# A change to a kernel

A Trainium2 kernel in Tile. Each change is traced through the code before it is run; then its result is given, and at the end why.

## The inputs

From the reference program:

~~~python
kernel_name = 'mk_prb_d1_jaxref_r8_c0c512'
~~~

The reference program's inputs, by name, type and shape:

~~~text
L0_attn_hidden_states: float32 [2, 512, 512]
L0_attn_qkv_w: float32 [12288, 512]
L0_attn_out_w: float32 [512, 4096]
L0_attn_gate_w: float32 [4096, 512]
L0_attn_norm_w: float32 [4096]
L0_ffn_W_base: float32 [512, 512]
L0_ffn_b_base: float32 [512]
L0_ffn_W_router: float32 [8, 512]
L0_ffn_A: float32 [8, 16, 512]
L0_ffn_B: float32 [8, 512, 16]
~~~

## The kernel

This version passes the check below.

~~~python
from contextlib import ExitStack
import numpy as np
import concourse.bass as bass
import concourse.tile as tile
from concourse import mybir
from concourse._compat import with_exitstack
from concourse.masks import make_identity
F32 = mybir.dt.float32
AF = mybir.ActivationFunctionType
ALU = mybir.AluOpType
AX = mybir.AxisListType
PSUM = bass.MemoryType.PSUM
DRAM = bass.MemoryType.DRAM
P = 128
B, S, HID = 2, 512, 512
H, D = 32, 128
KC = HID // P
TB = S // P
NT = B * TB
HG = 4
NG = H // HG
NP = H // 2
NE, R = 8, 16
ER = NE * R
SCALING = 32 / R
EPS = 1e-5
LOWEST = -3.0e38
SLOPE = (1 / 2 ** (8 / H)) ** (np.arange(H) + 1.0) * (1.0 - 1 / (32 - 1 + 1e-5) + 1e-5)
BLOCK_DECAY = [float(x) for x in np.exp(-SLOPE * P).astype(np.float32)]
@with_exitstack
def attn_moe_kernel(ctx: ExitStack, tc: tile.TileContext, x, qk_w, v_w, gate_w, out_w, norm_w,
                    decay, base_w, base_b, router_a_w, lora_b, out):
    nc = tc.nc
    def pool(name, space=None, bufs=1):
        kw = {"space": space} if space is not None else {}
        return ctx.enter_context(tc.tile_pool(name=name, bufs=bufs, **kw))
    keep = pool("keep")
    dram = pool("dram", DRAM)
    gated_pool = pool("gated_pool")
    wts = pool("wts")
    ps = pool("ps", PSUM)
    banks = {"ch": 4, "sc": 2, "at": 2}
    def bank(tag):
        return ps.tile([P, 512], F32, tag=tag, name=f"ps_{tag}", bufs=banks[tag])
    def mm(o, lhsT, rhs, start, stop):
        nc.tensor.matmul(o, lhsT, rhs, start=start, stop=stop)
    ssq = [keep.tile([P, S], F32, tag=f"ssq{b}", name=f"ssq{b}") for b in range(B)]
    ident = keep.tile([P, P], F32, tag="ident", name="ident")
    ones = keep.tile([P, 1], F32, tag="ones", name="ones")
    nw = keep.tile([P, H], F32, tag="nw", name="nw")
    xnT = [wts.tile([P, KC, S], F32, tag=f"xnT{b}", name=f"xnT{b}") for b in range(B)]
    xsum = [wts.tile([P, 2, S], F32, tag=f"xsum{i}", name=f"xsum{i}") for i in range(4)]
    g_kept = [dram.tile([P, 2, 2, B, S // 2], F32, tag=f"g_kept{p}", name=f"g_kept{p}") for p in range(NP)]
    x_kept = dram.tile([P, NT, HID], F32, tag="x_kept", name="x_kept")
    def inv_sqrt(sp, mean_sq, n, name, scale=None):
        a = sp.tile([P, n], F32, tag=f"{name}a", name=f"{name}a")
        y = sp.tile([P, n], F32, tag=f"{name}y", name=f"{name}y")
        z = sp.tile([P, n], F32, tag=f"{name}z", name=f"{name}z")
        if scale is None:
            nc.vector.tensor_scalar_add(a, mean_sq, EPS)
        else:
            nc.vector.tensor_scalar(a, mean_sq, scale, EPS, ALU.mult, ALU.add)
        nc.scalar.activation(z, a, AF.Sqrt)
        nc.vector.reciprocal(y, z)
        nc.vector.tensor_tensor(z, y, y, ALU.mult)
        nc.vector.tensor_tensor(z, z, a, ALU.mult)
        nc.vector.tensor_scalar(z, z, -0.5, 1.5, ALU.mult, ALU.add)
        nc.vector.tensor_tensor(y, y, z, ALU.mult)
        return y
    units, masks = {}, {}
    def load_unit(name):
        kind, i = name
        w = wts.tile([P, 2, KC, P], F32, tag="w", name="w", bufs=6)
        if kind == "qk":
            nc.sync.dma_start(w, qk_w[i])
        elif kind == "g":
            for j in range(2):
                nc.sync.dma_start(w[:, j], gate_w[2 * i + j])
        else:
            for j in range(2):
                g, h = divmod(2 * i + j, HG)
                nc.sync.dma_start(w[:, j], v_w[g][:, :, h * D : (h + 1) * D])
        s = wts.tile([P, 4, 2, P], F32, tag="ws", name="ws", bufs=3)
        a11, a12, a21, a22 = w[:, 0, 0:2], w[:, 0, 2:4], w[:, 1, 0:2], w[:, 1, 2:4]
        nc.gpsimd.tensor_tensor(s[:, 0], a21, a22, ALU.add)
        nc.gpsimd.tensor_tensor(s[:, 1], s[:, 0], a11, ALU.subtract)
        nc.gpsimd.tensor_tensor(s[:, 2], a11, a21, ALU.subtract)
        nc.gpsimd.tensor_tensor(s[:, 3], a12, s[:, 1], ALU.subtract)
        units[name] = w, s
    def unit_names(p):
        return [("qk", 2 * p), ("v", p), ("g", p), ("qk", 2 * p + 1)] if p < NP else []
    def load_pair(p):
        if p >= NP:
            return
        for j in range(2):
            m = wts.tile([P, 2, P], F32, tag="mask", name="mask", bufs=4)
            nc.sync.dma_start(m[:, 0, :], decay[2 * p + j][:, :P])
            nc.sync.dma_start(m[:, 1, :], decay[2 * p + j][P - 1, P : 2 * P].partition_broadcast(P))
            masks[2 * p + j] = m
    with tc.tile_pool(name="setup", bufs=1) as sp:
        x_sb = [sp.tile([P, HID], F32, tag=f"x{t}", name=f"x{t}") for t in range(NT)]
        make_identity(nc, ident)
        nc.gpsimd.memset(ones, 1.0)
        wra = sp.tile([P, KC, NE + ER], F32, tag="wra", name="wra")
        wbase = sp.tile([P, KC, HID], F32, tag="wbase", name="wbase")
        wlb = sp.tile([P, HID], F32, tag="wlb", name="wlb")
        bias = sp.tile([P, HID], F32, tag="bias", name="bias")
        for t in range(NT):
            nc.sync.dma_start(x_sb[t], x[t * P : (t + 1) * P, :])
            if t == 2:
                nc.sync.dma_start(wra, router_a_w)
        nc.sync.dma_start(wbase, base_w)
        nc.sync.dma_start(bias, base_b.partition_broadcast(P))
        nc.sync.dma_start(wlb, lora_b)
        for name in unit_names(0):
            load_unit(name)
        nc.sync.dma_start(nw, norm_w)
        nc.gpsimd.tensor_scalar(nw, nw, 0.5, None, ALU.mult)
        load_pair(0)
        def base(t):
            b, tt = divmod(t, TB)
            bp = bank("ch")
            for c in range(KC):
                mm(bp, xnT[b][:, c, tt * P : (tt + 1) * P], wbase[:, c, :], c == 0, c == KC - 1)
            nc.vector.tensor_tensor(x_sb[t], x_sb[t], bp, ALU.add)
        lg = sp.tile([P, NT, NE], F32, tag="lg", name="lg")
        hl = sp.tile([P, NT, NE, R], F32, tag="hl", name="hl")
        stats = sp.tile([P, NT, 6], F32, tag="stats", name="stats")
        mv = sp.tile([P, NT, 2], F32, tag="mv", name="mv")
        for g, ts in enumerate(((0,), (1, 2), (3, 4, 5), (6, 7))):
            for t in ts:
                nc.vector.bn_stats(stats[:, t, :], x_sb[t])
                nc.vector.bn_aggr(mv[:, t, :], stats[:, t, :])
            rstd = inv_sqrt(sp, mv[:, ts[0] : ts[-1] + 1, 1], len(ts), f"ln{g}")
            for i, t in enumerate(ts):
                b, tt = divmod(t, TB)
                xn = sp.tile([P, HID], F32, tag="xn", name="xn", bufs=4)
                nc.vector.tensor_scalar(xn, x_sb[t], mv[:, t, 0:1], rstd[:, i : i + 1],
                                        ALU.subtract, ALU.mult)
                tp = bank("ch")
                for c in range(KC):
                    nc.tensor.transpose(tp[:, c * P : (c + 1) * P], xn[:, c * P : (c + 1) * P], ident)
                nc.scalar.copy(xnT[b][:, :, tt * P : (tt + 1) * P],
                               tp.rearrange("p (c s) -> p c s", c=KC))
                ra = bank("sc")
                for c in range(KC):
                    mm(ra[:, : NE + ER], xnT[b][:, c, tt * P : (tt + 1) * P], wra[:, c, :],
                       c == 0, c == KC - 1)
                nc.scalar.copy(lg[:, t, :], ra[:, :NE])
                nc.scalar.copy(hl[:, t].rearrange("p e r -> p (e r)"), ra[:, NE : NE + ER])
                if t > 2:
                    base(t - 3)
        for t in range(NT - 3, NT):
            base(t)
        prio = sp.tile([P, NT, NE], F32, tag="prio", name="prio")
        for e in range(NE):
            nc.gpsimd.memset(prio[:, :, e : e + 1], float(NE - e))
        def small(name, shape):
            return sp.tile(shape, F32, tag=name, name=name)
        def wide(v):
            return v.unsqueeze(2).to_broadcast([P, NT, NE])
        def largest(lg_, n):
            m, c, hit = small(f"m{n}", [P, NT]), small(f"c{n}", [P, NT]), small(f"hit{n}", [P, NT, NE])
            nc.vector.tensor_reduce(m, lg_, AX.X, ALU.max)
            nc.vector.tensor_tensor(hit, lg_, wide(m), ALU.is_equal)
            nc.vector.tensor_tensor(hit, hit, prio, ALU.mult)
            nc.vector.tensor_reduce(c, hit, AX.X, ALU.max)
            nc.vector.tensor_tensor(hit, hit, wide(c), ALU.is_equal)
            return m, hit
        m1, hit1 = largest(lg, 1)
        lg2 = small("lg2", [P, NT, NE])
        nc.vector.scalar_tensor_tensor(lg2, hit1, LOWEST, lg, ALU.mult, ALU.add)
        m2, hit2 = largest(lg2, 2)
        e2, w1, w2 = (small(n, [P, NT]) for n in ("e2", "w1", "w2"))
        nc.vector.tensor_tensor(e2, m2, m1, ALU.subtract)
        nc.scalar.activation(e2, e2, AF.Exp)
        nc.vector.tensor_scalar_add(w1, e2, 1.0)
        nc.vector.reciprocal(w1, w1)
        nc.vector.tensor_scalar_mul(w1, w1, SCALING)
        nc.vector.tensor_tensor(w2, w1, e2, ALU.mult)
        nc.vector.tensor_tensor(hit1, hit1, wide(w1), ALU.mult)
        nc.vector.tensor_tensor(hit2, hit2, wide(w2), ALU.mult)
        nc.vector.tensor_tensor(hit1, hit1, hit2, ALU.add)
        nc.vector.tensor_tensor(hl.rearrange("p t e r -> p (t e) r"),
                                hl.rearrange("p t e r -> p (t e) r"),
                                hit1.rearrange("p t e -> p (t e)").unsqueeze(2).to_broadcast([P, NT * NE, R]),
                                ALU.mult)
        b11, b12, b21, b22 = xnT[0][:, 0:2], xnT[1][:, 0:2], xnT[0][:, 2:4], xnT[1][:, 2:4]
        nc.vector.tensor_tensor(xsum[0], b12, b11, ALU.subtract)
        nc.vector.tensor_tensor(xsum[1], b22, xsum[0], ALU.subtract)
        nc.vector.tensor_tensor(xsum[2], b22, b12, ALU.subtract)
        nc.vector.tensor_tensor(xsum[3], b21, xsum[1], ALU.subtract)
        for t in range(NT):
            nc.gpsimd.tensor_tensor(x_sb[t], x_sb[t], bias, ALU.add)
        for q in range(NT // 4):
            tp = bank("ch")
            for i in range(4):
                nc.tensor.transpose(tp[:, i * P : (i + 1) * P],
                                    hl[:, q * 4 + i].rearrange("p e r -> p (e r)"), ident)
            hT = sp.tile([P, 4 * P], F32, tag="hT", name="hT", bufs=2)
            nc.scalar.copy(hT, tp)
            for i in range(4):
                t = q * 4 + i
                lp = bank("ch")
                mm(lp, hT[:, i * P : (i + 1) * P], wlb, True, True)
                nc.vector.tensor_tensor(x_sb[t], x_sb[t], lp, ALU.add)
                nc.sync.dma_start(x_kept[:, t, :], x_sb[t])
    first_phase = ctx.enter_context(ExitStack())
    work = first_phase.enter_context(tc.tile_pool(name="work", bufs=1))
    qT, kT, v_sb, gate = {}, {}, {}, {}
    rms = {}
    def tmp(tag, bufs):
        return work.tile([P, S], F32, tag=tag, name=tag, bufs=bufs)
    def product(o, a, b, first, flip):
        def step(o_, lhsT, rhs, start, stop):
            nc.tensor.matmul(o_, lhsT, rhs, start=start, stop=stop, skip_group_check=True)
        if not flip:
            for c in range(2):
                step(o, a[:, c, :], b[:, c, :], first and c == 0, c == 1)
            return
        for i in range(TB):
            for c in range(2):
                step(o[:, i * P : (i + 1) * P], b[:, c, i * P : (i + 1) * P], a[:, c, :],
                     first and i == 0 and c == 0, c == 1)
    def unit(name):
        kind, n = name
        w, s = units.pop(name)
        t1, t2, t3, t4 = xsum
        flip = kind == "v"
        def done(f, b, c):
            if kind == "qk":
                to, tag = ((qT, "q"), (kT, "k"))[f]
                to[n, b] = tmp(tag, 6)
                nc.scalar.activation(to[n, b], c, AF.Silu)
            elif kind == "v":
                v_sb[2 * n + f, b] = tmp("v", 8)
                nc.scalar.activation(v_sb[2 * n + f, b], c, AF.Silu)
            else:
                gate[2 * n + f, b] = tmp("gate", 6)
                nc.scalar.activation(gate[2 * n + f, b], c, AF.Tanh, scale=0.5)
        def add(tag, bufs, p, t):
            o = tmp(tag, bufs)
            nc.vector.tensor_tensor(o, p, t, ALU.add)
            return o
        b11, b12, b21, b22 = xnT[0][:, 0:2], xnT[1][:, 0:2], xnT[0][:, 2:4], xnT[1][:, 2:4]
        pa = bank("ch")
        product(pa, w[:, 0, 0:2], b11, True, flip)
        p1 = tmp("p1", 1)
        nc.scalar.copy(p1, pa)
        yield
        pb = bank("ch")
        product(pb, s[:, 1], t2, True, flip)
        u2 = add("u2", 2, pb, p1)
        yield
        pc = bank("ch")
        product(pc, s[:, 0], t1, True, flip)
        u4 = add("u4", 1, pc, u2)
        yield
        pd = bank("ch")
        product(pd, s[:, 2], t3, True, flip)
        done(1, 1, add("c", 3, pd, u4))
        yield
        product(pa, w[:, 0, 2:4], b21, False, flip)
        done(0, 0, pa)
        yield
        product(pc, s[:, 3], b22, False, flip)
        done(0, 1, add("c", 3, pc, u2))
        yield
        product(pd, w[:, 1, 2:4], t4, False, flip)
        done(1, 0, add("c", 3, pd, u2))
        yield
    def attend(head, b):
        q, k, v = qT.pop((head, b)), kT.pop((head, b)), v_sb.pop((head, b))
        mask = masks[head]
        pk = bank("sc")
        for j in range(TB - 1):
            nc.tensor.transpose(pk[:, j * P : (j + 1) * P], k[:, j * P : (j + 1) * P], ident)
        kd = work.tile([P, TB - 1, P], F32, tag="kd", name="kd", bufs=2)
        nc.scalar.activation(kd.rearrange("p j d -> p (j d)"), pk[:, : (TB - 1) * P], AF.Copy,
                             scale=mask[:, 0, P - 1 : P])
        pc = bank("sc")
        for j in range(TB):
            mm(pc[:, j * P : (j + 1) * P], k[:, j * P : (j + 1) * P], q[:, j * P : (j + 1) * P], True, True)
        sc = work.tile([P, TB, P], F32, tag="scores", name="scores", bufs=2)
        nc.vector.tensor_tensor(sc, pc.rearrange("p (j n) -> p j n", j=TB),
                                mask[:, 0, :].unsqueeze(1).to_broadcast([P, TB, P]), ALU.mult)
        qd = work.tile([P, TB - 1, P], F32, tag="qd", name="qd", bufs=2)
        nc.gpsimd.tensor_tensor(qd, q[:, P:].rearrange("p (j n) -> p j n", j=TB - 1),
                                mask[:, 1, :].unsqueeze(1).to_broadcast([P, TB - 1, P]), ALU.mult)
        yield
        pu = bank("sc")
        for j in range(TB - 1):
            mm(pu[:, j * P : (j + 1) * P], kd[:, j, :], v[:, j * P : (j + 1) * P], True, True)
        state = work.tile([P, TB - 1, D], F32, tag="state", name="state", bufs=2)
        nc.vector.tensor_copy(state[:, 0, :], pu[:, :P])
        for j in range(1, TB - 1):
            nc.vector.scalar_tensor_tensor(state[:, j, :], state[:, j - 1, :], BLOCK_DECAY[head],
                                           pu[:, j * P : (j + 1) * P], ALU.mult, ALU.add)
        yield
        pa = bank("at")
        for j in range(TB):
            o = pa[:, j * P : (j + 1) * P]
            mm(o, v[:, j * P : (j + 1) * P], sc[:, j, :], True, j == 0)
            if j:
                mm(o, state[:, j - 1, :], qd[:, j - 1, :], False, True)
        if head == 0:
            nc.scalar.activation(ssq[b], pa, AF.Square)
        else:
            sq = tmp("sq", 2)
            nc.scalar.activation(sq, pa, AF.Square)
            nc.gpsimd.tensor_tensor(ssq[b], ssq[b], sq, ALU.add)
        gT = tmp("gT", 3)
        nc.vector.scalar_tensor_tensor(gT, gate.pop((head, b)), 1.0, pa, ALU.add, ALU.mult)
        nc.sync.dma_start(g_kept[head // 2][:, :, head % 2, b, :], gT.rearrange("p (f s) -> p f s", f=2))
        yield
    def projections(p):
        after = unit_names(p + 1)
        for i, name in enumerate(unit_names(p)):
            for j, _ in enumerate(unit(name)):
                if j == 0 and after:
                    load_unit(after[i])
                yield
    for _ in projections(0):
        pass
    HT, HO = S // 2, HID // 2
    w_o, gated, gsum, wsum = {}, {}, {}, {}
    FIRST, LAST = (1, 6, 5, 7), (2, 3, 4)
    def load_out_w(p, where, tag, bufs=None):
        g, h = divmod(2 * p, HG)
        w = where.tile([P, 2, HID], F32, tag=tag, name="wo", bufs=bufs)
        nc.sync.dma_start(w, out_w[g][:, h : h + 2, :])
        for j in range(2):
            nc.scalar.activation(w[:, j, :], w[:, j, :], AF.Copy, scale=nw[:, 2 * p + j : 2 * p + j + 1])
        w_o[p] = w
    def load_gated(f, p):
        gated[f, p] = gated_pool.tile([P, 2, B, HT], F32, tag="gated", name="gated", bufs=4)
        nc.sync.dma_start(gated[f, p], g_kept[p][:, f])
    def operands(f, p):
        a = gated[f, p]
        s = gsum[f, p] = gated_pool.tile([P, 4, HT], F32, tag="gsum", name="gsum", bufs=3)
        nc.vector.tensor_tensor(s[:, 0], a[:, 0, 1], a[:, 1, 1], ALU.add)
        nc.vector.tensor_tensor(s[:, 1], s[:, 0], a[:, 0, 0], ALU.subtract)
        nc.vector.tensor_tensor(s[:, 2], a[:, 0, 0], a[:, 0, 1], ALU.subtract)
        nc.vector.tensor_tensor(s[:, 3], a[:, 1, 0], s[:, 1], ALU.subtract)
        w = w_o[p]
        b11, b12, b21, b22 = w[:, 0, :HO], w[:, 0, HO:], w[:, 1, :HO], w[:, 1, HO:]
        t = wsum[f, p] = wts.tile([P, 4, HO], F32, tag="ws", name="wsum", bufs=3)
        nc.gpsimd.tensor_tensor(t[:, 0], b12, b11, ALU.subtract)
        nc.gpsimd.tensor_tensor(t[:, 1], b22, t[:, 0], ALU.subtract)
        nc.gpsimd.tensor_tensor(t[:, 2], b22, b12, ALU.subtract)
        nc.gpsimd.tensor_tensor(t[:, 3], b21, t[:, 1], ALU.subtract)
    def out_product(f, p, n, sums):
        a, s, w, t = gated[f, p], gsum[f, p], w_o[p], wsum[f, p]
        l, r = {1: (a[:, 0, 0], w[:, 0, :HO]), 2: (a[:, 1, 0], w[:, 1, :HO]), 3: (s[:, 3], w[:, 1, HO:]),
                4: (a[:, 1, 1], t[:, 3]), 5: (s[:, 0], t[:, 0]), 6: (s[:, 1], t[:, 1]),
                7: (s[:, 2], t[:, 2])}[n]
        for i in range(2):
            nc.tensor.matmul(sums[n][:, i * HO : (i + 1) * HO], l[:, i * P : (i + 1) * P], r,
                             start=p == 0 and i == 0, stop=p == NP - 1, skip_group_check=True)
    EARLY = 3
    sums = [{}, {}]
    for p in range(NP):
        load_pair(p + 1)
        mine = projections(p + 1)
        if p == NP - 2:
            for i in range(2):
                load_out_w(i, wts, "w", 6)
            for i in range(EARLY):
                load_gated(0, i)
        if p == NP - 1:
            for i in range(2, 6):
                load_out_w(i, wts, "w", 6)
            for n in FIRST:
                sums[0][n] = bank("ch")
            for i in range(EARLY):
                operands(0, i)
            early = iter([(i, n) for i in range(EARLY) for n in FIRST])
        gap = 0
        for head, b in ((2 * p, 0), (2 * p + 1, 0), (2 * p, 1), (2 * p + 1, 1)):
            for _ in attend(head, b):
                for _ in range(2 + (gap % 3 == 0)):
                    next(mine, None)
                if p == NP - 1:
                    out_product(0, *next(early), sums[0])
                gap += 1
        for _ in mine:
            pass
    first_phase.close()
    late = pool("late")
    pr = bank("at")
    sums[0][2], sums[0][3], sums[0][4] = bank("sc"), bank("sc"), bank("at")
    load_gated(0, EARLY)
    for i in range(EARLY):
        for n in LAST:
            out_product(0, i, n, sums[0])
        if i == 0:
            rms = []
            for b in range(B):
                for tt in range(TB):
                    mm(pr[:, b * TB + tt : b * TB + tt + 1], ssq[b][:, tt * P : (tt + 1) * P], ones, True, True)
            rms = inv_sqrt(late, pr[:, : B * TB], B * TB, "rms", 1.0 / (H * D))
    x_back = late.tile([P, NT, HID], F32, tag="x_back", name="x_back")
    todo = [(0, p) for p in range(EARLY, NP)] + [(1, p) for p in range(NP)]
    HELD = 3
    def finish(f, n, b, half, u, v):
        y = late.tile([P, 2, HO], F32, tag=f"y{n}", name=f"y{n}")
        for i in range(2):
            t = b * TB + 2 * f + i
            nc.vector.scalar_tensor_tensor(y[:, i], u[:, i * HO : (i + 1) * HO], rms[:, t : t + 1],
                                           x_back[:, t, half * HO : (half + 1) * HO], ALU.mult, ALU.add)
        for i in range(2):
            t = b * TB + 2 * f + i
            nc.vector.scalar_tensor_tensor(y[:, i], v[:, i * HO : (i + 1) * HO], rms[:, t : t + 1],
                                           y[:, i], ALU.mult, ALU.add)
            nc.sync.dma_start(out[t * P : (t + 1) * P, half * HO : (half + 1) * HO], y[:, i])
    def whole(n):
        return late.tile([P, 2 * HO], F32, tag=n, name=n)
    def first_results(f):
        m = sums[f]
        p1, p5, u2, u3, u4 = (whole(n) for n in ("p1", "p5", "u2", "u3", "u4"))
        nc.scalar.copy(p1, m[1])
        nc.vector.tensor_tensor(u2, m[6], p1, ALU.add)
        nc.scalar.copy(p5, m[5])
        nc.vector.tensor_tensor(u3, m[7], u2, ALU.add)
        nc.vector.tensor_tensor(u4, u2, p5, ALU.add)
        return p1, p5, u3, u4
    for i, (f, p) in enumerate(todo):
        if i + 1 < len(todo):
            load_gated(*todo[i + 1])
        if f == 0:
            if 6 <= p + 2 < NP:
                load_out_w(p + 2, late, f"wo{p + 2}")
            if p == NP // 2:
                nc.sync.dma_start(x_back, x_kept)
        if (f, p) == (1, 0):
            sums[1][1] = bank("at")
            for n in (6, 5, 7):
                sums[1][n] = bank("ch")
            sums[1][2], sums[1][3], sums[1][4] = bank("sc"), bank("sc"), bank("ch")
        operands(f, p)
        for n in FIRST + (LAST if f == 0 or p < NP - HELD else ()):
            out_product(f, p, n, sums[f])
        if (f, p) == (0, NP - 1):
            p1, p5, u3, u4 = first_results(0)
            finish(0, 1, 0, 0, p1, sums[0][2])
            finish(0, 2, 0, 1, u4, sums[0][3])
            finish(0, 3, 1, 0, u3, sums[0][4])
            finish(0, 4, 1, 1, u3, p5)
    for n in LAST:
        for p in range(NP - HELD, NP):
            out_product(1, p, n, sums[1])
        if n == 2:
            p1, p5, u3, u4 = first_results(1)
            finish(1, 4, 1, 1, u3, p5)
            finish(1, 1, 0, 0, p1, sums[1][2])
        else:
            finish(1, n, *((0, 1, u4) if n == 3 else (1, 0, u3)), sums[1][n])
def _decay():
    base = 1.0 / 2.0 ** (8.0 / H)
    slope = base ** (np.arange(H) + 1.0) * (1.0 - 1 / (32 - 1 + 1e-5) + 1e-5)
    dist = np.arange(S)[None, :] - np.arange(P)[:, None]
    table = np.where(dist >= 0, np.exp(-slope[:, None, None] * np.maximum(dist, 0)), 0.0)
    return table.astype(np.float32)
def _chunked(w):
    return w.reshape(w.shape[0], KC, P).transpose(2, 1, 0)
def kernel(**inputs):
    import concourse.bacc as bacc
    from concourse.bass_utils import run_bass_kernel_spmd
    a = {n.removeprefix("L0_"): np.asarray(v) for n, v in inputs.items()}
    qkv = a["attn_qkv_w"].reshape(H, 3, D, KC, P)
    router_a = np.concatenate([a["ffn_W_router"], a["ffn_A"].reshape(ER, HID)], axis=0)
    laid = {
        "x": a["attn_hidden_states"].reshape(B * S, HID),
        "qk_w": qkv[:, :2].transpose(0, 4, 1, 3, 2),
        "v_w": qkv[:, 2].reshape(NG, HG, D, KC, P).transpose(0, 4, 3, 1, 2).reshape(NG, P, KC, HG * D),
        "gate_w": a["attn_gate_w"].reshape(H, D, KC, P).transpose(0, 3, 2, 1),
        "out_w": a["attn_out_w"].reshape(HID, NG, HG, D).transpose(1, 3, 2, 0),
        "norm_w": a["attn_norm_w"].reshape(H, D).transpose(1, 0),
        "decay": _decay(),
        "base_w": _chunked(a["ffn_W_base"]),
        "base_b": a["ffn_b_base"],
        "router_a_w": _chunked(router_a),
        "lora_b": a["ffn_B"].transpose(0, 2, 1).reshape(ER, HID),
    }
    nc = bacc.Bacc("TRN2", target_bir_lowering=False, num_devices=1)
    arrays, args = {}, []
    for name, v in laid.items():
        v = np.ascontiguousarray(v)
        arrays[f"in_{name}"] = v
        args.append(nc.dram_tensor(f"in_{name}", v.shape, mybir.dt.from_np(v.dtype), kind="ExternalInput").ap())
    args.append(nc.dram_tensor("out_0", (B * S, HID), F32, kind="ExternalOutput").ap())
    with tile.TileContext(nc) as tc:
        attn_moe_kernel(tc, *args)
    r = run_bass_kernel_spmd(nc, [arrays], core_ids=[0])
    return r.results[0]["out_0"].reshape(B, S, HID)
~~~

## The check

Each version is built for the chip and then run in the instruction-level simulator with its race detector on. The run must end, and the outputs must be finite and agree with the reference within bounds. A version can fail by a data race, a semaphore race, a deadlock, NaN or inf, wrong values, a read of memory that it has not written, or a refusal by the build. The simulator fills memory that was never written with NaN and refuses most reads of bytes that still belong to an earlier tile. Tile gives a tile its slot at its first write; tiles of one tag take their slots in the order in which the code first writes them, while other ready work may be reordered; a deadlock over slots is found when the kernel is built. The race detector takes semaphore waits and drains, with what follows from them, as order. Queue order serves between TensorE's matmuls and transposes, except in the row-tile case below; on another engine it does not order a compute instruction's write after an earlier compute instruction's read, whatever the distance. It also counts as data races, when nothing orders them, two engines on one PSUM bank and 32-partition quadrant, reads included; two matmuls from different row tiles of one tiling mode into one bank and quadrant; and two Pool instructions in which different Q7 cores both read or both write the same 16 partitions, the cores being counted from each operand's start partition. A wait on an engine's compute instruction covers its earlier compute instructions. Most reads of SBUF or PSUM bytes last written under another tensor's name are refused, padding included.

## Change 1, to the kernel above

~~~diff
--- before.py
+++ after.py
@@ -36,10 +36,11 @@
         return ctx.enter_context(tc.tile_pool(name=name, bufs=bufs, **kw))
     keep = pool("keep")
     dram = pool("dram", DRAM)
-    gated_pool = pool("gated_pool")
     wts = pool("wts")
-    ps = pool("ps", PSUM)
-    banks = {"ch": 4, "sc": 2, "at": 2}
+    phase_a = ctx.enter_context(ExitStack())
+    ps = phase_a.enter_context(tc.tile_pool(name="ps_a", bufs=1, space=PSUM))
+    seeded = [ps.tile([P, 512], F32, tag=f"sd{i}", name=f"sd{i}") for i in range(4)]
+    banks = {"fr": 3, "ra": 1}
     def bank(tag):
         return ps.tile([P, 512], F32, tag=tag, name=f"ps_{tag}", bufs=banks[tag])
     def mm(o, lhsT, rhs, start, stop):
@@ -51,6 +52,8 @@
     xnT = [wts.tile([P, KC, S], F32, tag=f"xnT{b}", name=f"xnT{b}") for b in range(B)]
     xsum = [wts.tile([P, 2, S], F32, tag=f"xsum{i}", name=f"xsum{i}") for i in range(4)]
     g_kept = [dram.tile([P, 2, 2, B, S // 2], F32, tag=f"g_kept{p}", name=f"g_kept{p}") for p in range(NP)]
+    v_kept, gate_kept = ([dram.tile([P, 2, HG, B, S], F32, tag=f"{n}_kept{i}", name=f"{n}_kept{i}")
+                          for i in range(NG // 2)] for n in ("v", "gate"))
     x_kept = dram.tile([P, NT, HID], F32, tag="x_kept", name="x_kept")
     def inv_sqrt(sp, mean_sq, n, name, scale=None):
         a = sp.tile([P, n], F32, tag=f"{name}a", name=f"{name}a")
@@ -68,27 +71,18 @@
         nc.vector.tensor_tensor(y, y, z, ALU.mult)
         return y
     units, masks = {}, {}
-    def load_unit(name):
-        kind, i = name
-        w = wts.tile([P, 2, KC, P], F32, tag="w", name="w", bufs=6)
-        if kind == "qk":
-            nc.sync.dma_start(w, qk_w[i])
-        elif kind == "g":
-            for j in range(2):
-                nc.sync.dma_start(w[:, j], gate_w[2 * i + j])
-        else:
-            for j in range(2):
-                g, h = divmod(2 * i + j, HG)
-                nc.sync.dma_start(w[:, j], v_w[g][:, :, h * D : (h + 1) * D])
-        s = wts.tile([P, 4, 2, P], F32, tag="ws", name="ws", bufs=3)
+    wts_of = [wts, wts]
+    def load_unit(i):
+        where = wts_of[i // 2 % 2]
+        w = where.tile([P, 2, KC, P], F32, tag="w", name="w", bufs=2)
+        nc.sync.dma_start(w, qk_w[i])
+        s = where.tile([P, 4, 2, P], F32, tag="ws", name="ws", bufs=2)
         a11, a12, a21, a22 = w[:, 0, 0:2], w[:, 0, 2:4], w[:, 1, 0:2], w[:, 1, 2:4]
         nc.gpsimd.tensor_tensor(s[:, 0], a21, a22, ALU.add)
         nc.gpsimd.tensor_tensor(s[:, 1], s[:, 0], a11, ALU.subtract)
         nc.gpsimd.tensor_tensor(s[:, 2], a11, a21, ALU.subtract)
         nc.gpsimd.tensor_tensor(s[:, 3], a12, s[:, 1], ALU.subtract)
-        units[name] = w, s
-    def unit_names(p):
-        return [("qk", 2 * p), ("v", p), ("g", p), ("qk", 2 * p + 1)] if p < NP else []
+        units[i] = w, s
     def load_pair(p):
         if p >= NP:
             return
@@ -97,6 +91,55 @@
             nc.sync.dma_start(m[:, 0, :], decay[2 * p + j][:, :P])
             nc.sync.dma_start(m[:, 1, :], decay[2 * p + j][P - 1, P : 2 * P].partition_broadcast(P))
             masks[2 * p + j] = m
+    aw = phase_a.enter_context(tc.tile_pool(name="aw", bufs=1))
+    NSET = 2 * (NG // 2)
+    raws, sums2, operand = {}, {}, {}
+    def load_set(n):
+        s_, kind = divmod(n, 2)
+        r = raws[n] = aw.tile([P, 2, HG * KC * P], F32, tag="raw", name="raw", bufs=2)
+        for u in range(2):
+            if kind == 0:
+                nc.sync.dma_start(r[:, u].rearrange("p (k f) -> p k f", k=KC), v_w[2 * s_ + u])
+            else:
+                for f in range(HG):
+                    nc.sync.dma_start(r[:, u, f * KC * P : (f + 1) * KC * P].rearrange("p (k d) -> p k d", k=KC),
+                                      gate_w[8 * s_ + 4 * u + f])
+    def raw_block(n, fo, ko):
+        if n % 2 == 0:
+            v = raws[n].rearrange("p u (ko ki fo y) -> p u ko ki fo y", ko=2, ki=2, fo=2)
+            return v[:, :, ko, :, fo, :]
+        v = raws[n].rearrange("p u (fo fi ko y) -> p u fo fi ko y", fo=2, fi=2, ko=2)
+        return v[:, :, fo, :, ko, :]
+    def inner(n, block, fi, ki):
+        x_, y_ = (ki, fi) if n % 2 == 0 else (fi, ki)
+        return block[:, :, x_, y_ * P : (y_ + 1) * P]
+    def encode(n, q):
+        def outer(k, a, b, op):
+            t = sums2[n, k] = aw.tile([P, 2, 2, 256], F32, tag="s", name="s", bufs=5)
+            nc.gpsimd.tensor_tensor(t, a, b, op)
+        if q == 6:
+            outer(1, raw_block(n, 1, 0), raw_block(n, 1, 1), ALU.add)
+            outer(2, sums2[n, 1], raw_block(n, 0, 0), ALU.subtract)
+        elif q == 7:
+            outer(3, raw_block(n, 0, 0), raw_block(n, 1, 0), ALU.subtract)
+        elif q == 3:
+            outer(4, raw_block(n, 0, 1), sums2[n, 2], ALU.subtract)
+        block = {1: lambda: raw_block(n, 0, 0), 2: lambda: raw_block(n, 0, 1), 3: lambda: sums2[n, 4],
+                 4: lambda: raw_block(n, 1, 1), 5: lambda: sums2[n, 1], 6: lambda: sums2[n, 2],
+                 7: lambda: sums2[n, 3]}[q]()
+        a11, a12, a21, a22 = (inner(n, block, i, j) for i in range(2) for j in range(2))
+        e = aw.tile([P, 4, 2, P], F32, tag="e", name="e", bufs=3)
+        nc.gpsimd.tensor_tensor(e[:, 0], a21, a22, ALU.add)
+        nc.gpsimd.tensor_tensor(e[:, 1], e[:, 0], a11, ALU.subtract)
+        nc.gpsimd.tensor_tensor(e[:, 2], a11, a21, ALU.subtract)
+        nc.gpsimd.tensor_tensor(e[:, 3], a12, e[:, 1], ALU.subtract)
+        operand[n, q] = {1: a11, 2: a12, 3: e[:, 3], 4: a22, 5: e[:, 0], 6: e[:, 1], 7: e[:, 2]}
+    rounds = []
+    for n in range(NSET):
+        start = {0: [(0, 1), (1, 1), (0, 6)], 1: [(1, 6), (0, 4)]}.get(n, [(n, 1), (n - 1, 4), (n, 6)])
+        rounds += start + [(n, q) for q in (2, 5, 7, 3)]
+    rounds.append((NSET - 1, 4))
+    xt = [aw.tile([P, 4, S // 2], F32, tag=f"xt{q}", name=f"xt{q}") for q in range(1, 8)]
     with tc.tile_pool(name="setup", bufs=1) as sp:
         x_sb = [sp.tile([P, HID], F32, tag=f"x{t}", name=f"x{t}") for t in range(NT)]
         make_identity(nc, ident)
@@ -112,14 +155,15 @@
         nc.sync.dma_start(wbase, base_w)
         nc.sync.dma_start(bias, base_b.partition_broadcast(P))
         nc.sync.dma_start(wlb, lora_b)
-        for name in unit_names(0):
-            load_unit(name)
+        load_set(0)
         nc.sync.dma_start(nw, norm_w)
+        load_set(1)
+        for i in range(2):
+            encode(*rounds[i])
         nc.gpsimd.tensor_scalar(nw, nw, 0.5, None, ALU.mult)
-        load_pair(0)
         def base(t):
             b, tt = divmod(t, TB)
-            bp = bank("ch")
+            bp = seeded[t % 4]
             for c in range(KC):
                 mm(bp, xnT[b][:, c, tt * P : (tt + 1) * P], wbase[:, c, :], c == 0, c == KC - 1)
             nc.vector.tensor_tensor(x_sb[t], x_sb[t], bp, ALU.add)
@@ -137,12 +181,12 @@
                 xn = sp.tile([P, HID], F32, tag="xn", name="xn", bufs=4)
                 nc.vector.tensor_scalar(xn, x_sb[t], mv[:, t, 0:1], rstd[:, i : i + 1],
                                         ALU.subtract, ALU.mult)
-                tp = bank("ch")
+                tp = bank("fr")
                 for c in range(KC):
                     nc.tensor.transpose(tp[:, c * P : (c + 1) * P], xn[:, c * P : (c + 1) * P], ident)
                 nc.scalar.copy(xnT[b][:, :, tt * P : (tt + 1) * P],
                                tp.rearrange("p (c s) -> p c s", c=KC))
-                ra = bank("sc")
+                ra = bank("ra")
                 for c in range(KC):
                     mm(ra[:, : NE + ER], xnT[b][:, c, tt * P : (tt + 1) * P], wra[:, c, :],
                        c == 0, c == KC - 1)
@@ -190,10 +234,19 @@
         nc.vector.tensor_tensor(xsum[1], b22, xsum[0], ALU.subtract)
         nc.vector.tensor_tensor(xsum[2], b22, b12, ALU.subtract)
         nc.vector.tensor_tensor(xsum[3], b21, xsum[1], ALU.subtract)
+        xo = dict(zip(range(1, 8), (b11, b21, b22, xsum[3], xsum[0], xsum[1], xsum[2])))
+        HB = S // 2
+        for q in (1, 6, 2, 5, 7, 3, 4):
+            i11, i12, i21, i22 = (xo[q][:, c, j * HB : (j + 1) * HB] for c in range(2) for j in range(2))
+            t = xt[q - 1]
+            nc.vector.tensor_tensor(t[:, 0], i12, i11, ALU.subtract)
+            nc.vector.tensor_tensor(t[:, 1], i22, t[:, 0], ALU.subtract)
+            nc.vector.tensor_tensor(t[:, 2], i22, i12, ALU.subtract)
+            nc.vector.tensor_tensor(t[:, 3], i21, t[:, 1], ALU.subtract)
         for t in range(NT):
             nc.gpsimd.tensor_tensor(x_sb[t], x_sb[t], bias, ALU.add)
         for q in range(NT // 4):
-            tp = bank("ch")
+            tp = bank("fr")
             for i in range(4):
                 nc.tensor.transpose(tp[:, i * P : (i + 1) * P],
                                     hl[:, q * 4 + i].rearrange("p e r -> p (e r)"), ident)
@@ -201,74 +254,178 @@
             nc.scalar.copy(hT, tp)
             for i in range(4):
                 t = q * 4 + i
-                lp = bank("ch")
+                lp = seeded[i]
                 mm(lp, hT[:, i * P : (i + 1) * P], wlb, True, True)
                 nc.vector.tensor_tensor(x_sb[t], x_sb[t], lp, ALU.add)
                 nc.sync.dma_start(x_kept[:, t, :], x_sb[t])
+    aw2 = phase_a.enter_context(tc.tile_pool(name="aw2", bufs=1))
+    turn = iter(range(10000))
+    state_of = {}
+    outer_sums = {}
+    def seed_bank():
+        return seeded[next(turn) % 4]
+    def temp(tag, bufs=2):
+        return aw2.tile([P, 512], F32, tag=tag, name=tag, bufs=bufs)
+    def inner_product(o, r, i, first):
+        n, q = rounds[r]
+        a = operand[n, q][i]
+        x_ = {1: xo[q][:, 0, :HB], 2: xo[q][:, 1, :HB], 3: xo[q][:, 1, HB:], 4: xt[q - 1][:, 3],
+              5: xt[q - 1][:, 0], 6: xt[q - 1][:, 1], 7: xt[q - 1][:, 2]}[i]
+        for u in range(2):
+            if n % 2 == 0:
+                for j in range(2):
+                    nc.tensor.matmul(o[:, (2 * u + j) * P : (2 * u + j + 1) * P], x_[:, j * P : (j + 1) * P],
+                                     a[:, u], start=first and u == 0 and j == 0, stop=True,
+                                     skip_group_check=True)
+            else:
+                nc.tensor.matmul(o[:, u * HB : (u + 1) * HB], a[:, u], x_, start=first and u == 0, stop=True,
+                                 skip_group_check=True)
+    ADDED = {1: [(None, "x1")], 6: [("x1", "u2")], 5: [("u2", "u4")], 7: [("u2", "u3"), ("u4", (1, 1))],
+             2: [("x1", (0, 0))], 3: [("u4", (0, 1))], 4: [("u3", (1, 0))]}
+    def result(n, fo, to, ij, v):
+        s_, kind = divmod(n, 2)
+        fi, ti = divmod(ij, 2)
+        if kind == 0:
+            nc.scalar.activation(v, v, AF.Silu)
+        else:
+            nc.scalar.activation(v, v, AF.Tanh, scale=0.5)
+        kept = (v_kept, gate_kept)[kind][s_]
+        nc.sync.dma_start(kept[:, :, 2 * fo + fi, to, ti * HB : (ti + 1) * HB],
+                          v.rearrange("p (u y) -> p u y", u=2))
+    def after(r, i):
+        n, q = rounds[r]
+        st = state_of[r]
+        adds = ADDED[q]
+        one = len(adds) == 1 and adds[0][0] is not None
+        def out_of(ij, v, more=None, c=None):
+            for src, to in adds:
+                if isinstance(to, str):
+                    o = outer_sums[n, to][:, ij]
+                else:
+                    o = temp("z", 6)
+                if more is not None and (src is None or one):
+                    nc.vector.tensor_tensor(o, v, more, ALU.add)
+                elif src is None:
+                    nc.scalar.copy(o, v)
+                else:
+                    nc.vector.tensor_tensor(o, v, outer_sums[n, src][:, ij], ALU.add)
+                if not isinstance(to, str):
+                    result(n, *to, ij, o)
+        def summed(v, more):
+            if len(adds) == 1:
+                return v, more
+            c = temp("c")
+            nc.vector.tensor_tensor(c, v, more, ALU.add)
+            return c, None
+        def taken(tag, v, ij):
+            o = temp(tag)
+            if one:
+                nc.vector.tensor_tensor(o, v, outer_sums[n, adds[0][0]][:, ij], ALU.add)
+            else:
+                nc.scalar.copy(o, v)
+            return o
+        if i == 1:
+            st["pb"] = seed_bank()
+            nc.scalar.copy(st["pb"], st["pa"])
+        elif i == 5:
+            st["y"] = taken("y", st["pc"], 3)
+        elif i == 2:
+            out_of(0, st["pa"])
+        elif i == 6:
+            st["pd"] = seed_bank()
+            nc.scalar.copy(st["pd"], st["pb"])
+            st["w"] = taken("w", st["pb"], 1)
+        elif i == 3:
+            out_of(1, *summed(st["pc"], st["w"]))
+        elif i == 7:
+            out_of(3, *summed(st["pd"], st["y"]))
+        elif i == 4:
+            out_of(2, st["pd"])
+    SLOTS = ((0, 1), (0, 5), (0, 2), (1, 7), (0, 6), (0, 3), (1, 4))
+    for k in range(7 * len(rounds) + 7):
+        r0, m = divmod(k, 7)
+        if m == 0:
+            if r0 + 2 < len(rounds):
+                encode(*rounds[r0 + 2])
+            if r0 < len(rounds):
+                n, q = rounds[r0]
+                state_of[r0] = {}
+                for _, to in ADDED[q]:
+                    if isinstance(to, str):
+                        outer_sums[n, to] = aw2.tile([P, 4, 512], F32, tag="sum", name="sum", bufs=4)
+                if q == 2 and 0 < n < NSET - 1:
+                    load_set(n + 1)
+                if (n, q) == (NSET - 1, 2):
+                    load_pair(0)
+                    for i in range(2):
+                        load_unit(i)
+        back, i = SLOTS[m]
+        r = r0 - back
+        if not 0 <= r < len(rounds):
+            continue
+        st = state_of[r]
+        if i in (1, 5):
+            st["pa" if i == 1 else "pc"] = bank("fr")
+        inner_product(st[{1: "pa", 2: "pa", 5: "pc", 3: "pc", 6: "pb", 7: "pd", 4: "pd"}[i]], r, i, i in (1, 5))
+        after(r, i)
+    phase_a.close()
+    ps = pool("ps", PSUM)
+    banks = {"ch": 4, "sc": 2, "at": 2}
+    gated_pool = pool("gated_pool")
+    wts_of[1] = pool("wts_odd")
     first_phase = ctx.enter_context(ExitStack())
     work = first_phase.enter_context(tc.tile_pool(name="work", bufs=1))
     qT, kT, v_sb, gate = {}, {}, {}, {}
-    rms = {}
     def tmp(tag, bufs):
         return work.tile([P, S], F32, tag=tag, name=tag, bufs=bufs)
-    def product(o, a, b, first, flip):
-        def step(o_, lhsT, rhs, start, stop):
-            nc.tensor.matmul(o_, lhsT, rhs, start=start, stop=stop, skip_group_check=True)
-        if not flip:
-            for c in range(2):
-                step(o, a[:, c, :], b[:, c, :], first and c == 0, c == 1)
-            return
-        for i in range(TB):
-            for c in range(2):
-                step(o[:, i * P : (i + 1) * P], b[:, c, i * P : (i + 1) * P], a[:, c, :],
-                     first and i == 0 and c == 0, c == 1)
-    def unit(name):
-        kind, n = name
-        w, s = units.pop(name)
-        t1, t2, t3, t4 = xsum
-        flip = kind == "v"
+    def product(o, a, b, first):
+        for c in range(2):
+            nc.tensor.matmul(o, a[:, c, :], b[:, c, :], start=first and c == 0, stop=c == 1,
+                             skip_group_check=True)
+    def unit(n):
+        w, s = units.pop(n)
         def done(f, b, c):
-            if kind == "qk":
-                to, tag = ((qT, "q"), (kT, "k"))[f]
-                to[n, b] = tmp(tag, 6)
-                nc.scalar.activation(to[n, b], c, AF.Silu)
-            elif kind == "v":
-                v_sb[2 * n + f, b] = tmp("v", 8)
-                nc.scalar.activation(v_sb[2 * n + f, b], c, AF.Silu)
-            else:
-                gate[2 * n + f, b] = tmp("gate", 6)
-                nc.scalar.activation(gate[2 * n + f, b], c, AF.Tanh, scale=0.5)
+            to, tag = ((qT, "q"), (kT, "k"))[f]
+            to[n, b] = tmp(tag, 6)
+            nc.scalar.activation(to[n, b], c, AF.Silu)
         def add(tag, bufs, p, t):
             o = tmp(tag, bufs)
             nc.vector.tensor_tensor(o, p, t, ALU.add)
             return o
-        b11, b12, b21, b22 = xnT[0][:, 0:2], xnT[1][:, 0:2], xnT[0][:, 2:4], xnT[1][:, 2:4]
         pa = bank("ch")
-        product(pa, w[:, 0, 0:2], b11, True, flip)
+        product(pa, w[:, 0, 0:2], xo[1], True)
         p1 = tmp("p1", 1)
         nc.scalar.copy(p1, pa)
         yield
         pb = bank("ch")
-        product(pb, s[:, 1], t2, True, flip)
+        product(pb, s[:, 1], xo[6], True)
         u2 = add("u2", 2, pb, p1)
         yield
         pc = bank("ch")
-        product(pc, s[:, 0], t1, True, flip)
+        product(pc, s[:, 0], xo[5], True)
         u4 = add("u4", 1, pc, u2)
         yield
         pd = bank("ch")
-        product(pd, s[:, 2], t3, True, flip)
+        product(pd, s[:, 2], xo[7], True)
         done(1, 1, add("c", 3, pd, u4))
         yield
-        product(pa, w[:, 0, 2:4], b21, False, flip)
+        product(pa, w[:, 0, 2:4], xo[2], False)
         done(0, 0, pa)
         yield
-        product(pc, s[:, 3], b22, False, flip)
+        product(pc, s[:, 3], xo[3], False)
         done(0, 1, add("c", 3, pc, u2))
         yield
-        product(pd, w[:, 1, 2:4], t4, False, flip)
+        product(pd, w[:, 1, 2:4], xo[4], False)
         done(1, 0, add("c", 3, pd, u2))
         yield
+    def load_vg(i):
+        if i >= H * B:
+            return
+        head, b = divmod(i, B)
+        s_, u, f = head // 8, head // HG % 2, head % HG
+        for to, tag, kept in ((v_sb, "v", v_kept), (gate, "gate", gate_kept)):
+            to[head, b] = tmp(tag, 5)
+            nc.sync.dma_start(to[head, b], kept[s_][:, u, f, b, :])
     def attend(head, b):
         q, k, v = qT.pop((head, b)), kT.pop((head, b)), v_sb.pop((head, b))
         mask = masks[head]
@@ -281,10 +438,10 @@
         pc = bank("sc")
         for j in range(TB):
             mm(pc[:, j * P : (j + 1) * P], k[:, j * P : (j + 1) * P], q[:, j * P : (j + 1) * P], True, True)
-        sc = work.tile([P, TB, P], F32, tag="scores", name="scores", bufs=2)
+        sc = work.tile([P, TB, P], F32, tag="scores", name="scores", bufs=3)
         nc.vector.tensor_tensor(sc, pc.rearrange("p (j n) -> p j n", j=TB),
                                 mask[:, 0, :].unsqueeze(1).to_broadcast([P, TB, P]), ALU.mult)
-        qd = work.tile([P, TB - 1, P], F32, tag="qd", name="qd", bufs=2)
+        qd = work.tile([P, TB - 1, P], F32, tag="qd", name="qd", bufs=3)
         nc.gpsimd.tensor_tensor(qd, q[:, P:].rearrange("p (j n) -> p j n", j=TB - 1),
                                 mask[:, 1, :].unsqueeze(1).to_broadcast([P, TB - 1, P]), ALU.mult)
         yield
@@ -314,12 +471,13 @@
         nc.sync.dma_start(g_kept[head // 2][:, :, head % 2, b, :], gT.rearrange("p (f s) -> p f s", f=2))
         yield
     def projections(p):
-        after = unit_names(p + 1)
-        for i, name in enumerate(unit_names(p)):
-            for j, _ in enumerate(unit(name)):
-                if j == 0 and after:
-                    load_unit(after[i])
+        for i in range(2 * p, min(2 * p + 2, H)):
+            for j, _ in enumerate(unit(i)):
+                if j == 0 and i + 2 < H:
+                    load_unit(i + 2)
                 yield
+    for i in range(2):
+        load_vg(i)
     for _ in projections(0):
         pass
     HT, HO = S // 2, HID // 2
@@ -344,7 +502,7 @@
         nc.vector.tensor_tensor(s[:, 3], a[:, 1, 0], s[:, 1], ALU.subtract)
         w = w_o[p]
         b11, b12, b21, b22 = w[:, 0, :HO], w[:, 0, HO:], w[:, 1, :HO], w[:, 1, HO:]
-        t = wsum[f, p] = wts.tile([P, 4, HO], F32, tag="ws", name="wsum", bufs=3)
+        t = wsum[f, p] = gated_pool.tile([P, 4, HO], F32, tag="wsum", name="wsum", bufs=3)
         nc.gpsimd.tensor_tensor(t[:, 0], b12, b11, ALU.subtract)
         nc.gpsimd.tensor_tensor(t[:, 1], b22, t[:, 0], ALU.subtract)
         nc.gpsimd.tensor_tensor(t[:, 2], b22, b12, ALU.subtract)
@@ -359,37 +517,51 @@
                              start=p == 0 and i == 0, stop=p == NP - 1, skip_group_check=True)
     EARLY = 3
     sums = [{}, {}]
-    for p in range(NP):
-        load_pair(p + 1)
-        mine = projections(p + 1)
-        if p == NP - 2:
-            for i in range(2):
-                load_out_w(i, wts, "w", 6)
-            for i in range(EARLY):
-                load_gated(0, i)
-        if p == NP - 1:
-            for i in range(2, 6):
-                load_out_w(i, wts, "w", 6)
-            for n in FIRST:
-                sums[0][n] = bank("ch")
-            for i in range(EARLY):
-                operands(0, i)
-            early = iter([(i, n) for i in range(EARLY) for n in FIRST])
-        gap = 0
-        for head, b in ((2 * p, 0), (2 * p + 1, 0), (2 * p, 1), (2 * p + 1, 1)):
-            for _ in attend(head, b):
-                for _ in range(2 + (gap % 3 == 0)):
+    early = iter([(i, n) for i in range(EARLY) for n in FIRST])
+    running = {}
+    for i in range(H * B + 2):
+        p, part = divmod(i, 4)
+        if part == 0:
+            load_pair(p + 1)
+            mine = projections(p + 1)
+            if p == NP - 2:
+                for j in range(2):
+                    load_out_w(j, wts_of[0], "w", 2)
+                for j in range(EARLY):
+                    load_gated(0, j)
+            if p == NP - 1:
+                for j in range(2, 4):
+                    load_out_w(j, wts_of[1], "w", 2)
+                for n in FIRST:
+                    sums[0][n] = bank("ch")
+                for j in range(EARLY):
+                    operands(0, j)
+        load_vg(i + 2)
+        if i < H * B:
+            running[i] = attend(*divmod(i, B))
+        for stage in range(3):
+            j = i - stage
+            if not 0 <= j < H * B:
+                continue
+            next(running[j])
+            if p < NP - 1:
+                for _ in range(2 if stage == 0 and part % 2 == 0 else 1):
                     next(mine, None)
-                if p == NP - 1:
-                    out_product(0, *next(early), sums[0])
-                gap += 1
-        for _ in mine:
-            pass
+            elif i < H * B - 1 or stage == 1:
+                for e in [next(early, None)]:
+                    if e:
+                        out_product(0, *e, sums[0])
+        if part == 3:
+            for _ in mine:
+                pass
+    for e in early:
+        out_product(0, *e, sums[0])
     first_phase.close()
     late = pool("late")
     pr = bank("at")
     sums[0][2], sums[0][3], sums[0][4] = bank("sc"), bank("sc"), bank("at")
     load_gated(0, EARLY)
+    load_out_w(4, late, "wo4")
     for i in range(EARLY):
         for n in LAST:
             out_product(0, i, n, sums[0])
@@ -428,7 +600,7 @@
         if i + 1 < len(todo):
             load_gated(*todo[i + 1])
         if f == 0:
-            if 6 <= p + 2 < NP:
+            if p + 2 < NP:
                 load_out_w(p + 2, late, f"wo{p + 2}")
             if p == NP // 2:
                 nc.sync.dma_start(x_back, x_kept)
~~~

### Trace

1. Hunks in order.
- Pools: `gated_pool` moves later. A `phase_a` stack holds `ps_a` with `seeded[0..3]`, `"fr": 3` and `"ra": 1`.
- DRAM: `v_kept` and `gate_kept`, four tiles each.
- `load_unit(i)`: qk only, in `wts_of[i // 2 % 2]`, two slots each for `w` and `ws`.
- Pool `aw`: `raw` 2, `s` 5, `e` 3, `xt` 7, plus `load_set`, `encode` and `rounds`.
- Setup: `base` and `lp` write `seeded`; `xo` and `xt` are built.
- Pool `aw2`: a two-level product for v and gate, results stored to DRAM. Then new `ps`, `gated_pool` and `wts_odd`.
- `unit` does q and k only; `load_vg` reloads v and gate; `scores` and `qd` get 3 slots.
- Main loop: three attend stages, skewed. Late: `wo4` onward in `late`.

2. PSUM. Phase A has 4+3+1 = 8 banks. `phase_a.close()` precedes `ps = pool("ps", PSUM)` with 4+2+2 = 8. `bank` reads `ps` and `banks` through the closure, so the rebinding takes effect.

3. SBUF at the fullest point, in bytes.
- keep: 4096+512+32+128 = 4768.
- wts: 16384 (xnT) + 16384 (xsum) + 8192 (w) + 8192 (ws) + 4096 (mask) = 53248.
- aw: 32768+20480+12288+28672 = 94208.
- aw2: z 12288, c, y and w 4096 each, sum 32768 = 57344.
- Total 209568 against about 208 KiB; about 3,200 remain.
- With setup (about 49376) in place of aw2: 201600.
- Phase B: keep and wts 58016, gated_pool 40960, wts_odd 16384, work about 84.5 KiB; near 197 KiB. Late is near 195 KiB. All fit.

4. Do the sets cover the data? Rounds: 7 for n=0, 6 for n=1, 7 for each of n=2..7, plus one: 56 = 8×7. Even raw is `(ko ki fo y)` = 2·2·2·256 = 2048, matching k by 512. Odd is `(fo fi ko y)`, matching f, k, d. `inner` gives `[P, 2, 128]` blocks with the same fi, ki meaning in both. `v_w[2*s_+u]` reaches 7 and `gate_w[8*s_+4*u+f]` reaches 31.

5. Is the raw slot overwritten too soon? `load_set(2)` is written at m=0 of index 9, while (0,4), index 8, still has products 7 and 4 to come. Release depends on all accessors, so the DMA waits for them, and they need nothing of set 2. `encode(2,1)` comes at r0=11, after the load. For n=2 the load is at index 16 and (1,4) is index 14. No cycle.

6. `e`: tile r+2 is asked for while r-1, r and r+1 live, with three slots. It waits for r-1, whose last product that reads `e` is product 7, at m=3 of round r; that product needs none of the waiting Pool work. `s`: at `encode(1,6)` set 0 holds four tiles, but s2_0 was last read by `encode(0,3)` at r0=4 and by (0,6), index 2. So s1_1 takes the fifth slot and s2_1 that one.

7. `sum`, four slots. Writes begin x1_0, x1_1, u2_0, u4_0, u3_0. Index 5 (u3_0) takes x1_0, last read by (0,2), index 3. Index 7 (u2_1) finds x1_1 alive, but u2_0's last reader is (0,7), which ends in round 6. The slots come from a free pool, so this is met without x1_1. Index 10 (u4_1) has u4_0, done in round 7; index 11 has u3_0, done in round 9. At index 13, u2_1 is free. No deadlock.

8. Are sums read before they are written? (0,6), index 2, reads `x1[:,3]` at m=1; it was written at round 1, m=3. (0,5), index 4, reads `u2[:,3]`, written at round 3, m=3. (0,3), index 6, reads `u4[:,3]` at m=1, written at round 5, m=3. Last set: indexes 53, 54, 55 hold 7, 3, 4, and u3 comes from 53. Each is in order.

9. Seeded accumulation carries the most risk. `nc.scalar.copy(st["pb"], st["pa"])` writes by ScalarE, then product 6 runs with `start=False`. The Trainium skill's PSUM page says such a matmul adds only where the bit is set, and that ScalarE does not change bits. Who sets them? `base(t)` and `lp = seeded[i]` each write all 512 columns and 128 partitions of every seeded bank. In the rounds, start is given only for i in (1, 5), and those go to `fr`. So no later clear touches a seeded bank, and the bits stay set.

10. In `fr`, the first quarter starts and clears the bank's bits; later quarters overwrite; products 2 and 3 then add. For raw operands the two u halves come by separate DMAs, but u=0 is loaded and multiplied first in program order. TensorE keeps issue order.

11. Seeded rotation: pb takes 0, 2, 0, 2 and pd 1, 3, 1, 3. pd_r lives to m=6 of r+1 while pd_{r+1} takes the other odd bank at m=4. pb ends at m=4 of its round. No aliasing. `fr` holds at most pa, pc and one more. y lives from m=1 to m=3 of the next round: two slots suffice.

12. Algebra. pa=p1, pb=p1+p6, pd=pb+p7 then +p4, pc=p5+p3. Results: pa+p2; pc+w with w=pb; pd+y with y=p5; pd. These are the four outputs of the old `unit`, and `ADDED` repeats that pattern outside. `xo` and `xt` indices match products 5, 6, 7 and 4. Where `one` holds, y and w already carry the outer addend; for q=7 `out_of` adds it from `outer_sums`. For q=7 `c` is an SBUF tensor.

13. Operand rules: every `tensor_tensor` has at most one PSUM input; the PSUM page allows fp32 ScalarE PSUM to PSUM; Pool touches only SBUF, all from partition 0, so its Q7 cores keep their own partitions.

14. DRAM layout: columns `(u y)` go to `kept[:, :, 2*fo+fi, to, ti*HB:...]`. Head is 8s_+4u+2fo+fi, as `load_vg` decodes. v columns are token block then d; gate columns are tokens. Each byte is written once before its load.

15. Main loop. At i, v holds i-2..i+2, five slots; the new one takes i-3, finished at i-1. `scores` and `qd` live three iterations, `kd` and `state` two. Projection steps per pair are 4+3+4+3 = 14. The seventh q tile comes in part 3, after the stage 0 reads of parts 0 and 1. At i=64 and 65 `projections` is empty and only old stages run; attend yields exactly three times.

16. Weight slots. Units 28 and 29 end in p=13 and `load_out_w` 0, 1 come at p=14; units 30, 31 end in p=14 and 2, 3 come at p=15. `wo4` is loaded before the late loop, and p=3..13 give 5..15. Early products: 9+1+1 = 11, the last by `for e in early`. `sums[0]` takes the four `ch` banks after all units have drained.

17. Forecast: no fault survives. The riskiest access is product 6 onto ScalarE data, closed by `base` and `lp` setting every bit. What remains is rounding of the two-level fp32 scheme, which looks small, and the narrow SBUF margin. The version should pass.

Verdict before the run: it passes the check (chance of passing: 86 in 100).

### Result

The version passed the check. It also gave the right result on a Trainium2 chip.

## Why change 1 passed

A near version read memory that it had not written, or went out of bounds:

~~~text
RuntimeError: Attempt to read data for sbuf tensor sum_523 (id: 80) accessed memory that's potentially conflicting with
  - x3_122 (line 143, id: 27)
~~~

From that version to this one:

~~~diff
--- before.py
+++ after.py
@@ -137,5 +137,6 @@
     rounds = []
     for n in range(NSET):
-        rounds += [(n, 1)] + [(n - 1, 4)] * (n > 0) + [(n, q) for q in (6, 2, 5, 7, 3)]
+        start = {0: [(0, 1), (1, 1), (0, 6)], 1: [(1, 6), (0, 4)]}.get(n, [(n, 1), (n - 1, 4), (n, 6)])
+        rounds += start + [(n, q) for q in (2, 5, 7, 3)]
     rounds.append((NSET - 1, 4))
     xt = [aw.tile([P, 4, S // 2], F32, tag=f"xt{q}", name=f"xt{q}") for q in range(1, 8)]
~~~

The easiest place to break is the read of an outer sum in a pipeline that finishes each round one round late. In round (0,6) `ADDED` makes `one` true, so `taken("y", st["pc"], 3)` reads `x1[:, 3]` at m=1. Those columns are written by `out_of(3, ...)` after product 7, which `SLOTS` runs with back 1 at m=3, that is, in the round after (0,1).

In the passing version the order is `[(0, 1), (1, 1), (0, 6)]`. The write falls in round 1, m=3, and the read in round 2, m=1. Later sets have (n-1,4) between (n,1) and (n,6), and (1,1) lies six rounds before (1,6).

The near version put (0,6) straight after (0,1) because `* (n > 0)` left the gap empty for n=0. The read at round 1, m=1 then came two slots ahead of the write. The message fits: `sum_523` was read while its bytes still belonged to `x3_122`, a `setup` tile whose space `aw2` had taken over. The message does not name the instruction; likely it is this VectorE add for `y`. The deciding rule, that a tile must be written before code reads it, comes from the check. The slot distances come from the code. Tile tracks dependencies in the order written, so it cannot make an earlier read wait for a later write.

The trace in hindsight. The forecast was right. Step 8 decided it: "(0,6), index 2, reads `x1[:,3]` at m=1; it was written at round 1, m=3". That is the exact pair the near version reversed, although the trace ranked the PSUM copy of step 9 as the riskier access. No step that bears on the verdict proved false. Two details are loose. Step 15's 14 projection steps per pair do not hold for pair 0, where the stages with `j < 0` are skipped: the stages give 2+2+4+3 = 11 and `for _ in mine` runs the last three. Step 10's "first quarter" holds for even sets only; in odd sets the first matmul covers a half of the bank. Recounted: 56 rounds, 209568 bytes with about 3,200 left, and 11 early products of 12 before the closing loop. The pass settles for the check the open doubts of step 17, the rounding of the two-level scheme and the narrow SBUF margin; the chip run shows the right result there too.

To carry over. When a hand-pipelined schedule lets part of a round finish in the next one, check for each consumer, at the first trips where a filler round may be missing, that the slot of each read comes after the slot of the producer's delayed write of the columns it reads.
